# Causal product attention: the PSUM-to-SBUF copy of each chunk's product sums moves from the vector engine to the scalar engine

A Trainium2 kernel in raw Bass, reviewed for correctness before it was run.

## The reference

~~~python
import numpy as np
import jax
import jax.numpy as jnp
def _softmax(x, axis=-1):
    return jax.nn.softmax(x, axis=axis)
def _gelu(x):
    return jax.nn.gelu(x, approximate=True)
def _silu(x):
    return jax.nn.silu(x)
def _sigmoid(x):
    return jax.nn.sigmoid(x)
def _layernorm(x, axis=-1, eps=1e-05):
    m = jnp.mean(x, axis=axis, keepdims=True)
    v = jnp.var(x, axis=axis, keepdims=True)
    return (x - m) / jnp.sqrt(v + eps)
def _scatter_add(tgt, idx, src, axis=0):
    return tgt.at[idx].add(src)
def _segment_sum(src, seg, n):
    return jax.ops.segment_sum(src, seg, n)
kernel_name = 'mk_hybrid_d1_jaxref_r4_c8ff23'
def setup_inputs(seed: int=0):
    np.random.seed(seed)
    _w = jnp.asarray
    def _L0_attn_a_setup():
        import jax, jax.numpy as jnp
        import numpy as np
        from jax import lax
        BLOCKS = 16
        NUM_HEADS = 8
        KEY_DIM = 64
        WIDTH = 128
        D_MODEL = 512
        def _forward(x, conv_w, conv_b, wq, bq, wk, bk, wv, bv, wo, bo, proj_w, proj_b):
            N, T, D = x.shape
            xp = jnp.pad(x, ((0, 0), (2, 0), (0, 0)))
            qkv = lax.conv_general_dilated(xp, conv_w, window_strides=(1,), padding='VALID', dimension_numbers=('NWC', 'WIO', 'NWC')) + conv_b
            q, k, v = jnp.split(qkv, 3, axis=-1)
            block_len = T // BLOCKS
            qb = q.reshape(N * BLOCKS, block_len, WIDTH)
            kb = k.reshape(N * BLOCKS, block_len, WIDTH)
            vb = v.reshape(N * BLOCKS, block_len, WIDTH)
            qh = jnp.einsum('bsd,dhk->bshk', qb, wq) + bq
            kh = jnp.einsum('bsd,dhk->bshk', kb, wk) + bk
            vh = jnp.einsum('bsd,dhk->bshk', vb, wv) + bv
            scale = 1.0 / jnp.sqrt(jnp.asarray(KEY_DIM, qh.dtype))
            scores = jnp.einsum('bqhk,bshk->bhqs', qh * scale, kh)
            causal = jnp.tril(jnp.ones((block_len, block_len), bool))
            scores = jnp.where(causal[None, None], scores, jnp.asarray(-1000000000.0, scores.dtype))
            attn = jax.nn.softmax(scores, axis=-1)
            ctx = jnp.einsum('bhqs,bshk->bqhk', attn, vh)
            mha_out = jnp.einsum('bqhk,hko->bqo', ctx, wo) + bo
            mha_out = mha_out.reshape(N, T, WIDTH)
            out = mha_out @ proj_w + proj_b
            return out
        key = jax.random.key(seed)
        ks = jax.random.split(key, 8)
        N, T = (4, 1024)
        s = lambda *sh: 0.02
        x = jax.random.normal(ks[0], (N, T, D_MODEL), jnp.float32)
        conv_w = jax.random.normal(ks[1], (3, D_MODEL, 3 * WIDTH), jnp.float32) * 0.02
        conv_b = jnp.zeros((3 * WIDTH,), jnp.float32)
        wq = jax.random.normal(ks[2], (WIDTH, NUM_HEADS, KEY_DIM), jnp.float32) * 0.05
        wk = jax.random.normal(ks[3], (WIDTH, NUM_HEADS, KEY_DIM), jnp.float32) * 0.05
        wv = jax.random.normal(ks[4], (WIDTH, NUM_HEADS, KEY_DIM), jnp.float32) * 0.05
        bq = jnp.zeros((NUM_HEADS, KEY_DIM), jnp.float32)
        bk = jnp.zeros((NUM_HEADS, KEY_DIM), jnp.float32)
        bv = jnp.zeros((NUM_HEADS, KEY_DIM), jnp.float32)
        wo = jax.random.normal(ks[5], (NUM_HEADS, KEY_DIM, WIDTH), jnp.float32) * 0.05
        bo = jnp.zeros((WIDTH,), jnp.float32)
        proj_w = jax.random.normal(ks[6], (WIDTH, D_MODEL), jnp.float32) * 0.05
        proj_b = jnp.zeros((D_MODEL,), jnp.float32)
        return dict(x=x, conv_w=conv_w, conv_b=conv_b, wq=wq, bq=bq, wk=wk, bk=bk, wv=wv, bv=bv, wo=wo, bo=bo, proj_w=proj_w, proj_b=proj_b)
    _L0_attn_a_in = _L0_attn_a_setup()
    def _L0_attn_b_setup():
        import jax, jax.numpy as jnp
        import numpy as np
        HEADS = 16
        key = jax.random.key(seed)
        ks = jax.random.split(key, 5)
        B, T, D = (2, 512, 512)
        s = 0.02
        return {'x': jax.random.normal(ks[0], (B, T, D), dtype=jnp.float32), 'Wq': jax.random.normal(ks[1], (D, D), dtype=jnp.float32) * s, 'Wk': jax.random.normal(ks[2], (D, D), dtype=jnp.float32) * s, 'Wv': jax.random.normal(ks[3], (D, D), dtype=jnp.float32) * s, 'Wo': jax.random.normal(ks[4], (D, D), dtype=jnp.float32) * s}
    _L0_attn_b_in = _L0_attn_b_setup()
    def _L0_ffn_setup():
        import jax, jax.numpy as jnp
        import numpy as np
        RANK = 64
        SCALING = 1.0 / RANK
        TEMPERATURE = 1.0
        key = jax.random.key(seed)
        k_x, k_a, k_b, k_w = jax.random.split(key, 4)
        B_, S, D = (4, 512, 512)
        E, R, O = (8, RANK, 512)
        x = jax.random.normal(k_x, (B_, S, D), dtype=jnp.float32)
        A = jax.random.normal(k_a, (E, R, D), dtype=jnp.float32) * (1.0 / np.sqrt(D))
        Bw = jax.random.normal(k_b, (E, O, R), dtype=jnp.float32) * 0.02
        Wr = jax.random.normal(k_w, (E, D), dtype=jnp.float32) * (1.0 / np.sqrt(D))
        br = jnp.zeros((E,), dtype=jnp.float32)
        return {'x': x, 'A': A, 'B': Bw, 'Wr': Wr, 'br': br}
    _L0_ffn_in = _L0_ffn_setup()
    _d = {'L0_attn_a_x': _L0_attn_a_in['x'], 'L0_attn_a_conv_w': _L0_attn_a_in['conv_w'], 'L0_attn_a_conv_b': _L0_attn_a_in['conv_b'], 'L0_attn_a_wq': _L0_attn_a_in['wq'], 'L0_attn_a_bq': _L0_attn_a_in['bq'], 'L0_attn_a_wk': _L0_attn_a_in['wk'], 'L0_attn_a_bk': _L0_attn_a_in['bk'], 'L0_attn_a_wv': _L0_attn_a_in['wv'], 'L0_attn_a_bv': _L0_attn_a_in['bv'], 'L0_attn_a_wo': _L0_attn_a_in['wo'], 'L0_attn_a_bo': _L0_attn_a_in['bo'], 'L0_attn_a_proj_w': _L0_attn_a_in['proj_w'], 'L0_attn_a_proj_b': _L0_attn_a_in['proj_b'], 'L0_attn_b_Wq': _L0_attn_b_in['Wq'], 'L0_attn_b_Wk': _L0_attn_b_in['Wk'], 'L0_attn_b_Wv': _L0_attn_b_in['Wv'], 'L0_attn_b_Wo': _L0_attn_b_in['Wo'], 'L0_ffn_A': _L0_ffn_in['A'], 'L0_ffn_B': _L0_ffn_in['B'], 'L0_ffn_Wr': _L0_ffn_in['Wr'], 'L0_ffn_br': _L0_ffn_in['br']}
    _x0 = _d['L0_attn_a_x']
    _d['L0_attn_a_x'] = jax.random.normal(jax.random.fold_in(jax.random.key(seed), 1), (2, 2048, 512), dtype=_x0.dtype)
    del _x0
    return _d
def reference(L0_attn_a_x, L0_attn_a_conv_w, L0_attn_a_conv_b, L0_attn_a_wq, L0_attn_a_bq, L0_attn_a_wk, L0_attn_a_bk, L0_attn_a_wv, L0_attn_a_bv, L0_attn_a_wo, L0_attn_a_bo, L0_attn_a_proj_w, L0_attn_a_proj_b, L0_attn_b_Wq, L0_attn_b_Wk, L0_attn_b_Wv, L0_attn_b_Wo, L0_ffn_A, L0_ffn_B, L0_ffn_Wr, L0_ffn_br):
    def _L0_attn_a_ref(x, conv_w, conv_b, wq, bq, wk, bk, wv, bv, wo, bo, proj_w, proj_b):
        import jax, jax.numpy as jnp
        import numpy as np
        from jax import lax
        BLOCKS = 16
        NUM_HEADS = 8
        KEY_DIM = 64
        WIDTH = 128
        D_MODEL = 512
        def _forward(x, conv_w, conv_b, wq, bq, wk, bk, wv, bv, wo, bo, proj_w, proj_b):
            N, T, D = x.shape
            xp = jnp.pad(x, ((0, 0), (2, 0), (0, 0)))
            qkv = lax.conv_general_dilated(xp, conv_w, window_strides=(1,), padding='VALID', dimension_numbers=('NWC', 'WIO', 'NWC')) + conv_b
            q, k, v = jnp.split(qkv, 3, axis=-1)
            block_len = T // BLOCKS
            qb = q.reshape(N * BLOCKS, block_len, WIDTH)
            kb = k.reshape(N * BLOCKS, block_len, WIDTH)
            vb = v.reshape(N * BLOCKS, block_len, WIDTH)
            qh = jnp.einsum('bsd,dhk->bshk', qb, wq) + bq
            kh = jnp.einsum('bsd,dhk->bshk', kb, wk) + bk
            vh = jnp.einsum('bsd,dhk->bshk', vb, wv) + bv
            scale = 1.0 / jnp.sqrt(jnp.asarray(KEY_DIM, qh.dtype))
            scores = jnp.einsum('bqhk,bshk->bhqs', qh * scale, kh)
            causal = jnp.tril(jnp.ones((block_len, block_len), bool))
            scores = jnp.where(causal[None, None], scores, jnp.asarray(-1000000000.0, scores.dtype))
            attn = jax.nn.softmax(scores, axis=-1)
            ctx = jnp.einsum('bhqs,bshk->bqhk', attn, vh)
            mha_out = jnp.einsum('bqhk,hko->bqo', ctx, wo) + bo
            mha_out = mha_out.reshape(N, T, WIDTH)
            out = mha_out @ proj_w + proj_b
            return out
        return _forward(x, conv_w, conv_b, wq, bq, wk, bk, wv, bv, wo, bo, proj_w, proj_b)
    def _L0_attn_b_ref(x, Wq, Wk, Wv, Wo):
        import jax, jax.numpy as jnp
        import numpy as np
        HEADS = 16
        B, T, _ = x.shape
        H = HEADS
        Dh = Wq.shape[1] // H
        q = (x @ Wq).reshape(B, T, H, Dh)
        k = (x @ Wk).reshape(B, T, H, Dh)
        v = (x @ Wv).reshape(B, T, H, Dh)
        scores = jnp.einsum('bthd,bshd->bhts', q, k)
        mask = jnp.tril(jnp.ones((T, T), dtype=scores.dtype))
        scores = scores * mask
        attn = jax.nn.softmax(scores / T ** 0.5, axis=-1)
        out = jnp.einsum('bhts,bshd->bthd', attn, v).reshape(B, T, H * Dh)
        return out @ Wo
    def _L0_ffn_ref(x, A, B, Wr, br):
        import jax, jax.numpy as jnp
        import numpy as np
        RANK = 64
        SCALING = 1.0 / RANK
        TEMPERATURE = 1.0
        batch, seq, d = x.shape
        E, out_dim = (B.shape[0], B.shape[1])
        x_flat = x.reshape(-1, d)
        logits = (x_flat @ Wr.T + br) / TEMPERATURE
        probs = jax.nn.softmax(logits, axis=-1)
        expert_idx = jnp.argmax(probs, axis=-1)
        expert_weight = jnp.max(probs, axis=-1)
        h = jnp.einsum('nd,erd->ner', x_flat, A)
        y = jnp.einsum('ner,eor->neo', h, B) * SCALING
        sel = jnp.take_along_axis(y, expert_idx[:, None, None], axis=1)[:, 0, :]
        out_flat = sel * expert_weight[:, None]
        return out_flat.reshape(batch, seq, out_dim)
    x = L0_attn_a_x
    x = x + _L0_attn_a_ref(_layernorm(x, axis=-1), L0_attn_a_conv_w, L0_attn_a_conv_b, L0_attn_a_wq, L0_attn_a_bq, L0_attn_a_wk, L0_attn_a_bk, L0_attn_a_wv, L0_attn_a_bv, L0_attn_a_wo, L0_attn_a_bo, L0_attn_a_proj_w, L0_attn_a_proj_b)
    x = x + _L0_ffn_ref(_layernorm(x, axis=-1), L0_ffn_A, L0_ffn_B, L0_ffn_Wr, L0_ffn_br)
    x = x + _L0_attn_b_ref(_layernorm(x, axis=-1), L0_attn_b_Wq, L0_attn_b_Wk, L0_attn_b_Wv, L0_attn_b_Wo)
    x = x + _L0_ffn_ref(_layernorm(x, axis=-1), L0_ffn_A, L0_ffn_B, L0_ffn_Wr, L0_ffn_br)
    return x
_drawn_inputs = setup_inputs
def setup_inputs(seed=0):
    import zlib
    import numpy as np
    out = dict(_drawn_inputs(seed))
    spreads = {'L0_attn_a_conv_b': (0.0, 0.1),
     'L0_attn_a_bq': (0.0, 0.8),
     'L0_attn_a_bk': (0.0, 0.8),
     'L0_attn_a_bv': (0.0, 0.1),
     'L0_attn_a_bo': (0.0, 0.1),
     'L0_attn_a_proj_b': (0.0, 0.1),
     'L0_ffn_br': (0.0, 0.8)}
    factors = {'L0_attn_a_wq': 5.86,
     'L0_attn_a_wk': 5.723,
     'L0_attn_b_Wq': 8.0,
     'L0_attn_b_Wk': 8.0,
     'L0_ffn_A': 8.0,
     'L0_ffn_B': 8.0,
     'L0_ffn_Wr': 8.0}
    for name, (base, spread) in spreads.items():
        noise = np.random.default_rng([zlib.crc32(name.encode()), seed]).standard_normal(out[name].shape)
        drawn = base * np.exp(spread * noise) if base else spread * noise
        out[name] = jnp.asarray(drawn.astype(out[name].dtype))
    for name, factor in factors.items():
        out[name] = (out[name] * factor).astype(out[name].dtype)
    return out
~~~

## The kernel before

This version passed the check below.

Parts that the change does not touch are left out, as marked.

~~~python
import concourse.bass as bass
from concourse import mybir
from contextlib import ExitStack
fp32 = mybir.dt.float32
f32r = mybir.dt.float32r
ALU = mybir.AluOpType
ACT = mybir.ActivationFunctionType
AX = mybir.AxisListType
P = 128
D = 512
KT = D // P
TOKENS = 4096
BATCH = 2
T = TOKENS // BATCH
CHUNK = 512
TT = CHUNK // P
CHUNKS = TOKENS // CHUNK
EPS = 1e-5
TAPS = 3
HALO = TAPS - 1
A_HEADS, A_DIM, A_WIDTH = 8, 64, 128
PAIRS = A_HEADS // 2
A_SCALE = A_DIM ** -0.5
EXPERTS, RANK = 8, 64
B_HEADS, B_DIM = 16, 32
TQ = T // P
B_SCALE = T ** -0.5
BANKS = 8
BIG = 3.0e38
# ... lines 30 to 37 left out
class Weights:
# ... lines 39 to 46 left out
    def write_high(self, act, n):
        split, _, staged = self.parts[n]
        act.wait_ge(self.arrived[n], 16)
        act.activation(split.high[:], staged, ACT.Copy).then_inc(self.high_ready, 1)
    def write_low(self, dve, n):
        split, _, staged = self.parts[n]
# ... lines 53 to 56 left out
def load_weights(nc, weights, others=()):
    with ExitStack() as ctx:
        raw = [ctx.enter_context(nc.sbuf_tensor(f"{n}_raw", list(s.high.shape), fp32)) for n, _, s in weights]
        arrived = [ctx.enter_context(nc.semaphore(f"{n}_arrived")) for n, _, _ in weights]
        others_in = ctx.enter_context(nc.semaphore("others_in"))
        weight_high = ctx.enter_context(nc.semaphore("weight_high"))
# ... lines 63 to 72 left out
        def _(act):
            for (_, _, split), tile, sem in zip(weights, raw, arrived):
                act.wait_ge(sem, 16)
                act.activation(split.high[:], tile[:], ACT.Copy).then_inc(weight_high, 1)
        @block.vector
        def _(dve):
            for n, ((_, _, split), tile) in enumerate(zip(weights, raw)):
                dve.wait_ge(weight_high, n + 1)
                dve.tensor_tensor(split.low[:], tile[:], split.high[:].bitcast(fp32), ALU.subtract)
# ... lines 82 to 84 left out
class Norm:
    def __init__(self, nc, ctx, tag):
        def sbuf(name, shape):
            return ctx.enter_context(nc.sbuf_tensor(f"{name}_{tag}", shape, fp32))
        def sem(name):
            return ctx.enter_context(nc.semaphore(f"{name}_{tag}"))
# ... lines 91 to 152 left out
def tile(n):
    return slice(n * P, (n + 1) * P)
def conv_attention(nc, x_in, x_out, w):
    with ExitStack() as ctx:
        def sbuf(name, shape, dt=fp32):
            return ctx.enter_context(nc.sbuf_tensor(f"{name}_a", shape, dt))
        def sem(name):
            return ctx.enter_context(nc.semaphore(f"{name}_a"))
# ... lines 161 to 171 left out
        CONVS = ("v", "q", "k")
        of_conv = {"q": 0, "k": 1, "v": 2}
        W_Q, W_K, W_V, W_LAST = 3, 4, 5, 7
        CONSTANTS = [
# ... lines 176 to 206 left out
        banks = ctx.enter_context(nc.psum_tensor("banks_a", [P, BANKS, CHUNK], fp32))
# ... lines 208 to 216 left out
        RING = 6
# ... lines 218 to 308 left out
        def _(pe):
            def convolve(c, taps):
                out = banks[:, conv_bank[c], :]
                for s in taps:
                    for k in range(KT):
                        last = product(
                            pe, out, conv[of_conv[c]], xT, (slice(None), s * KT + k),
                            (slice(None), k, slice(s, s + CHUNK)), s == 0 and k == 0, s == TAPS - 1 and k == KT - 1,
                        )
                if s == TAPS - 1:
                    last.then_inc(conv_filled, 1)
            def heads(out, weight, j, of):
                product(pe, out, weight, qkv[of], (slice(None), tile(j)), slice(None), True, True).then_inc(bank_filled, 1)
            pe.wait_ge(identity_loaded, 16)
            pe.wait_ge(norm.xn_ready, 1)
            for k in range(KT):
                turn(pe, banks[:, k, :], norm.xn, tile(k), identity).then_inc(bank_filled, 1)
            pe.wait_ge(drained_by_dve, KT)
            for n, c in enumerate(CONVS):
                weights.wait(pe, n)
                if n == 2:
# ... lines 330 to 336 left out
            def step(i, last):
# ... lines 338 to 350 left out
                def scores(j):
                    if j == 0:
                        await_drained(by_act, 0)
                    else:
                        needs(by_act, ("k", j))
                    for h, out in enumerate(fill(("s", j, 0), ("s", j, 1))):
                        rows = slice(64 * h, 64 * h + 64)
                        for t in range(TT):
                            done = pe.matmul(
                                out[:, tile(t)], qh[j % 2][rows, tile(t)], kh[j % 2][rows, tile(t)], start=True, stop=True
                            )
                        done.then_inc(bank_filled, 1)
# ... lines 363 to 366 left out
                def turn_probs(j):
                    outs = fill(("t", j, 0), ("t", j, 1))
                    for h in range(2):
                        pe.wait_ge(probs_ready, 2 * PAIRS * i + 2 * j + h + 1)
                        turn(pe, outs[h], probs[j % 2][h], slice(0, P), identity).then_inc(bank_filled, 1)
                def contexts(j):
                    (out,) = fill(("c", j))
# ... lines 374 to 376 left out
                    for t in range(TT):
                        for h in range(2):
                            rows = slice(64 * h, 64 * h + 64)
                            done = pe.matmul(
                                out[rows, tile(t)], vh[:, t, j * P + 64 * h : j * P + 64 * h + 64], probsT[h][:, tile(t)],
                                start=True, stop=True,
                            )
# ... lines 384 to 397 left out
                for t in range(TT):
                    (out,) = fill(("v", t))
                    product(pe, out, qkv[2], wv, (slice(None), tile(t)), slice(None), True, True).then_inc(bank_filled, 1)
                queries_and_keys(1)
                convolve_next("v", 0)
# ... lines 403 to 424 left out
                for j in range(PAIRS):
                    if j == PAIRS - 1:
                        needs(by_dve, ("c", j))
                    elif j == 0:
                        needs(by_dve, ("c", PAIRS - 2))
                    done = product(pe, out, wo, ctxT, (slice(None), j), (slice(None), j), j == 0, j == PAIRS - 1)
                done.then_inc(bank_filled, 2)
                if not last:
# ... lines 433 to 435 left out
                for t in range(TT):
                    (out,) = fill(("o", t))
                    product(pe, out, mixT, proj, (slice(None), tile(t)), slice(None), True, True).then_inc(bank_filled, 1)
            all_steps(pe, step)
        @block.scalar
        def _(act):
            act.wait_ge(halo_cleared, 2)
            act.wait_ge(constants_loaded, 16 * len(CONSTANTS))
            def turned_high(chunk, filled, bank):
                act.activation(
                    xT.high[:, :, 0:HALO], xT.high[:, :, CHUNK:].bitcast(fp32), ACT.Copy, scale=keep[:, bass.ds(chunk, 1)]
                ).then_inc(halo_high, 1)
                act.wait_ge(halo_high, chunk + 1)
                for k in range(KT):
                    act.wait_ge(bank_filled, filled(k))
                    act.activation(xT.high[:, k, HALO:], bank(k), ACT.Copy).then_inc(high_ready, 1)
            def conv_to_high(c, chunk):
                of = of_conv[c]
# ... lines 454 to 457 left out
            def drain(filled, out, bank, bias=None):
                act.wait_ge(bank_filled, filled)
                if bias is None:
                    act.activation(out, bank, ACT.Copy).then_inc(drained_by_act, 1)
                else:
                    act.activation(out, bank, ACT.Identity, bias=bias).then_inc(drained_by_act, 1)
            turned_high(0, lambda k: k + 1, lambda k: banks[:, k, :])
            for n, c in enumerate(CONVS):
                weights.write_high(act, n)
            conv_to_high("v", 0)
# ... lines 468 to 520 left out
        def _(dve):
# ... lines 522 to 542 left out
            turned_low(0, lambda k: k + 1, lambda k: banks[:, k, :])
            for n, c in enumerate(CONVS):
                weights.write_low(dve, n)
            conv_to_low("v", 0)
# ... lines 547 to 609 left out
class Experts:
    def __init__(self, nc, ctx, w):
        def sbuf(name, shape, dt=fp32):
            return ctx.enter_context(nc.sbuf_tensor(f"{name}_e", shape, dt))
        def sem(name):
            return ctx.enter_context(nc.semaphore(f"{name}_e"))
# ... lines 616 to 632 left out
def routed_experts(nc, x_in, x_out, experts, tag, load_experts):
    with ExitStack() as ctx:
        def sbuf(name, shape, dt=fp32):
            return ctx.enter_context(nc.sbuf_tensor(f"{name}_{tag}", shape, dt))
        def sem(name):
            return ctx.enter_context(nc.semaphore(f"{name}_{tag}"))
# ... lines 639 to 653 left out
        banks = ctx.enter_context(nc.psum_tensor(f"banks_{tag}", [P, BANKS, CHUNK], fp32))
# ... lines 655 to 657 left out
        X_BANKS, HT_BANKS, OUT_BANKS, H_BANKS, LOGITS = (0, 1, 2, 3), (4, 5, 6, 0), (1, 2, 3, 1), (4, 5, 6, 4), 7
        BEFORE, TILES = 2 * KT, 4 * KT
        GATE_STEPS = 10
# ... lines 661 to 706 left out
        def _(pe):
# ... lines 708 to 720 left out
            def four_tiles(bank_of, left, right, reused):
                for t in range(TT):
                    if t == TT - 1:
                        pe.wait_ge(bank_drained, reused)
                    for k in range(KT):
                        last = product(
                            pe, banks[:, bank_of[t], :], left, right, (slice(None), k, tile(t)), (slice(None), k),
                            k == 0, k == KT - 1,
                        )
# ... lines 730 to 762 left out
        def _(act):
            def high(n, bank, out):
                act.wait_ge(bank_filled, n + 1)
                act.activation(out, banks[:, bank, :], ACT.Copy).then_inc(high_ready, 1)
            def exponentials(chunk):
                act.wait_ge(gate_steps, GATE_STEPS * chunk + 4)
# ... lines 769 to 856 left out
def project_qkv(nc, x_in, qT, kT, v, w):
    with ExitStack() as ctx:
        def sbuf(name, shape, dt=fp32):
            return ctx.enter_context(nc.sbuf_tensor(f"{name}_p", shape, dt))
        def sem(name):
            return ctx.enter_context(nc.semaphore(f"{name}_p"))
# ... lines 863 to 871 left out
        banks = ctx.enter_context(nc.psum_tensor("banks_p", [P, BANKS, CHUNK], fp32))
# ... lines 873 to 875 left out
        SPLITS = 12
        HEAD_PAIRS = B_HEADS // 2
        CHUNKS_PER_SEQUENCE = T // CHUNK
# ... lines 879 to 914 left out
        def _(pe):
            with pe.Fori(0, CHUNKS) as i:
# ... lines 917 to 923 left out
                for at, weight in ((Q0, weights[0]), (K0, weights[1])):
                    for m in range(KT):
                        out = fill(at + m, X0 + KT - 1)
                        for k in range(KT):
                            last = product(pe, out, weight, xT, (slice(None), k, tile(m)), (slice(None), k), k == 0, k == KT - 1)
                        last.then_inc(bank_filled, 1)
                for t in range(TT):
                    out = fill(V0 + t)
                    for k in range(KT):
                        last = product(pe, out, xT, weights[2], (slice(None), k, tile(t)), (slice(None), k), k == 0, k == KT - 1)
                    last.then_inc(bank_filled, 1)
        @block.scalar
        def _(act):
            with act.Fori(0, CHUNKS) as i:
                for at, split, done in ((X0, xT, None), (Q0, outT[0], queries_stored), (K0, outT[1], keys_stored)):
                    if done is not None:
                        act.wait_ge(done, 2 * KT * 16 * i)
                    for k in range(KT):
                        act.wait_ge(bank_filled, TILES * i + at + k + 1)
                        act.activation(split.high[:, k, :], banks[:, (at + k) % BANKS, :], ACT.Copy).then_inc(high_ready, 1)
        @block.vector
        def _(dve):
# ... lines 946 to 962 left out
HEAD_PAIRS = B_HEADS // 2
PAIR_DIM = 2 * B_DIM
WITH_SUM = B_DIM + 1
def sum_later_values(nc, v, later, w):
    with ExitStack() as ctx:
        def sbuf(name, shape, dt=fp32):
            return ctx.enter_context(nc.sbuf_tensor(f"{name}_s", shape, dt))
        def sem(name):
            return ctx.enter_context(nc.semaphore(f"{name}_s"))
# ... lines 972 to 976 left out
        banks = ctx.enter_context(nc.psum_tensor("banks_s", [P, BANKS, D], fp32))
# ... lines 978 to 1009 left out
        def _(pe):
            pe.wait_ge(constants_loaded, 16)
            pe.wait_ge(ones_set, 2)
            with pe.Fori(0, BATCH) as b:
                pe.wait_ge(values_loaded, 16 * TQ * (b + 1))
                for n, t in enumerate(reversed(range(TQ))):
                    if n > 0:
                        pe.wait_ge(rest_ready, (TQ - 1) * b + n)
# ... lines 1018 to 1021 left out
        def _(act):
            with act.Fori(0, BATCH) as b:
                act.wait_ge(stored, 16 * TQ * b)
                for n, t in enumerate(reversed(range(TQ))):
                    act.wait_ge(bank_filled, TQ * b + n + 1)
                    act.activation(sums[:, t, :], banks[:, n % BANKS, :], ACT.Copy).then_inc(bank_drained, 1)
def causal_product_attention(nc, qT, kT, v, later, context, w):
    with ExitStack() as ctx:
        def sbuf(name, shape, dt=fp32):
            return ctx.enter_context(nc.sbuf_tensor(f"{name}_b", shape, dt))
        def sem(name):
            return ctx.enter_context(nc.semaphore(f"{name}_b"))
        ROWS = 3 * B_DIM
        PEAK_ROW = ROWS
        QC = T // CHUNK
        GPAIRS = BATCH * HEAD_PAIRS
        units = [(c, j) for c in range(QC) for j in range(TT * c + TT)]
        UNITS = len(units)
        pieces = [(h, i, k) for h in range(2) for i in range(TQ) for k in range(i // TT + 1)]
        PIECES = len(pieces)
        LAG = 3
        PIECE_TO = 36
        PEAKS_AT = PIECE_TO + 1
        TURN_LAG = 3
        KEPT = 5
        DIAGONALS = TQ
        ends = [sum(TT * d + TT for d in range(c + 1)) - 1 for c in range(QC)]
        NORM_STEPS = 2
        def pieces_at(u):
# ... lines 1051 to 1056 left out
        keys = [sbuf(f"keys{e}", [P, 2, T], f32r) for e in range(2)]
        values = [sbuf(f"values{e}", [P, TQ, 2, WITH_SUM]) for e in range(2)]
        later_values = sbuf("later_values", [P, TQ, 2, WITH_SUM])
        counts = sbuf("counts", [P, TQ])
        later_part = [sbuf(f"later_part{e}", [P, TQ, 2, WITH_SUM]) for e in range(2)]
        exps = [sbuf(f"exps{n}", [P, 2, CHUNK]) for n in range(KEPT)]
        identity = sbuf("identity", [P, P])
# ... lines 1064 to 1070 left out
        later_weight = sbuf("later_weight", [P, 2, TQ])
        sumsT = sbuf("sumsT", [P, CHUNK])
        numerator = sbuf("numerator", [P, TT, 2, WITH_SUM])
        over_sum = sbuf("over_sum", [P, TT, 2])
        out = sbuf("out", [P, TQ, 2, B_DIM])
        banks = ctx.enter_context(nc.psum_tensor("banks_b", [P, BANKS, CHUNK], fp32))
        SCORES, PRODUCTS = 2, 6
        constants_loaded, constants_set, counts_loaded = sem("constants_loaded"), sem("constants_set"), sem("counts_loaded")
        counts_set = sem("counts_set")
        queries_loaded = [[sem(f"queries_loaded{e}{c}") for c in range(QC)] for e in range(2)]
        keys_loaded = [[sem(f"keys_loaded{e}{c}") for c in range(QC)] for e in range(2)]
        values_loaded, later_loaded = sem("values_loaded"), sem("later_loaded")
        piece_filled, piece_taken, peaks_taken, peaks_negated = sem("piece_filled"), sem("piece_taken"), sem("peaks_taken"), sem("peaks_negated")
        peaks_turned, peaks_copied, peak_rows_loaded = sem("peaks_turned"), sem("peaks_copied"), sem("peak_rows_loaded")
        later_weight_ready, later_part_ready = sem("later_weight_ready"), sem("later_part_ready")
        scores_filled, exp_done, diagonal_masked = sem("scores_filled"), sem("exp_done"), sem("diagonal_masked")
        products_done, sums_copied, chunk_turned, norm_steps, chunk_out = (
            sem("products_done"), sem("sums_copied"), sem("chunk_turned"), sem("norm_steps"), sem("chunk_out"))
        stored, blocks_masked = sem("stored"), sem("blocks_masked")
        block = ctx.enter_context(nc.Block())
        PARTS = 3
        VALUE_LOADS = 2
        TAIL = LAG + TURN_LAG + 1
        def for_pairs(engine, at, rounds=(GPAIRS - 2) // 2):
            def step(e, g, first=False):
                for u in range(UNITS):
                    if u < TAIL and not first:
                        at(1 - e, g - 1, UNITS + u)
                    at(e, g, u)
            step(0, 0, first=True)
# ... lines 1101 to 1105 left out
            for u in range(TAIL):
                at(1, GPAIRS - 1, UNITS + u)
        def is_last(g):
            return isinstance(g, int) and g == GPAIRS - 1
# ... lines 1110 to 1119 left out
        def _(sp):
# ... lines 1121 to 1123 left out
            def load_chunk(e, g, c, tiles, view, done, halves):
                for n, half in enumerate(halves):
                    sp.dma_start(
                        tiles[e][n * B_DIM : (n + 1) * B_DIM, :, c * CHUNK : (c + 1) * CHUNK].bitcast(fp32),
# ... lines 1128 to 1149 left out
            for e in range(2):
                for c in range(QC):
                    load_queries(e, e, c)
                    load_keys(e, e, c)
# ... lines 1154 to 1156 left out
            def at(e, g, u):
                if u == LAG and not is_last(g):
                    wait_for(sp, products_done, UNITS * g)
                    sp.wait_ge(later_part_ready, g + 1)
                    load_values(1 - e, g + 1)
                if u == PEAKS_AT and not is_last(g):
                    load_peak_rows(1 - e, g + 1)
                if not isinstance(g, int) or g < GPAIRS - 2:
                    for c in range(QC):
                        if u == ends[c] + 1:
                            sp.wait_ge(scores_filled, UNITS * g + ends[c] + 1)
                            load_queries(e, g + 2, c)
                        if u == ends[QC - 2] + 1 + TT * (c + 1):
                            sp.wait_ge(scores_filled, UNITS * g + ends[QC - 2] + 1 + TT * (c + 1))
                            load_keys(e, g + 2, c)
                if u == UNITS + LAG + TURN_LAG:
                    sp.wait_ge(chunk_out, QC * (g + 1))
                    sp.dma_start(
                        context[g, :, :].rearrange("(t p) c -> p t c", p=P), out[:].rearrange("p t h c -> p t (h c)")
# ... lines 1176 to 1179 left out
        def _(pool):
            for e in range(2):
                pool.memset(values[e][:, :, :, B_DIM:], 1.0).then_inc(constants_set, 1)
            pool.memset(sumsT[:], 0.0).then_inc(constants_set, 1)
            pool.memset(piece_peaks[:], 0.0).then_inc(constants_set, 1)
            for e in range(2):
# ... lines 1186 to 1194 left out
            def weigh_later(e, g):
                pool.wait_ge(later_loaded, 16 * VALUE_LOADS * (g + 1))
                pool.wait_ge(later_weight_ready, g + 1)
                pool.tensor_tensor(
                    later_part[e][:], later_values[:],
                    later_weight[:].rearrange("p h (t a) -> p t h a", a=1).broadcast_to([P, TQ, 2, WITH_SUM]), ALU.mult,
                ).then_inc(later_part_ready, 1)
            weigh_later(0, 0)
            def at(e, g, u):
                if u < UNITS and is_diagonal(u):
                    pool.wait_ge(exp_done, UNITS * g + u + 1)
                    corner = exps[u % KEPT][:, :, 0:P]
                    pool.tensor_tensor(
                        corner, corner, since[:].rearrange("p (a q) -> p a q", a=1).broadcast_to([P, 2, P]), ALU.mult
                    ).then_inc(diagonal_masked, 1)
                if u == PEAKS_AT and not is_last(g):
                    wait_for(pool, chunk_out, QC * g)
                    weigh_later(1 - e, g + 1)
            for_pairs(pool, at)
        @block.tensor
        def _(pe):
# ... lines 1216 to 1224 left out
                wait_for(pe, piece_taken, PIECES * g + n - 1)
                width = min(CHUNK, P * (i + 1) - CHUNK * k)
                pe.matmul(
                    banks[:, n % 2, 0:width], queries[e][0:ROWS, h, tile(i)],
                    keys[e][0:ROWS, h, CHUNK * k : CHUNK * k + width], start=True, stop=True,
                ).then_inc(piece_filled, 1)
            def turn_peaks(g):
                pe.wait_ge(peaks_negated, g + 1)
                pe.transpose(banks[0 : 2 * TQ, 0, 0:P], minus_peaks[:].bitcast(fp32), identity[:]).then_inc(peaks_turned, 1)
            for n in range(PIECES):
                piece(0, 0, n)
            turn_peaks(0)
            def turn_sums(g, c):
                pe.wait_ge(sums_copied, QC * g + c + 1)
                for t in range(TT):
                    last = pe.transpose(banks[:, PRODUCTS + c % 2, tile(t)], sumsT[:, tile(t)], identity[:])
                last.then_inc(chunk_turned, 1)
            def scores(e, g, u):
                c, j = units[u]
                if u == 0:
                    pe.wait_ge(peak_rows_loaded, 32 * (g + 1))
                wait_for(pe, exp_done, UNITS * g + u - 1)
                q0 = query_start(c, j)
                width = CHUNK * (c + 1) - q0
                for h in range(2):
                    last = pe.matmul(
                        banks[:, SCORES + 2 * (u % 2) + h, 0:width], keys[e][0 : ROWS + 1, h, tile(j)],
                        queries[e][0 : ROWS + 1, h, q0 : q0 + width], start=True, stop=True,
                    )
                last.then_inc(scores_filled, 1)
            def products(e, g, u):
                c, j = units[u]
                pe.wait_ge(exp_done, UNITS * g + u + 1)
                if u == 0:
                    pe.wait_ge(values_loaded, 16 * VALUE_LOADS * (g + 1))
                if is_diagonal(u):
                    pe.wait_ge(diagonal_masked, DIAGONALS * g + diagonals(u))
                if j == 0:
                    wait_for(pe, chunk_out, QC * g + c - 1)
                width = CHUNK * (c + 1) - query_start(c, j)
                for h in range(2):
                    last = pe.matmul(
                        banks[64 * h : 64 * h + WITH_SUM, PRODUCTS + c % 2, CHUNK - width :], values[e][:, j, h, :],
                        exps[u % KEPT][:, h, 0:width], start=j == 0, stop=j == TT * c + TT - 1,
                    )
                last.then_inc(products_done, 1)
            def at(e, g, u):
                for c, end in enumerate(ends):
                    if u == end + LAG + TURN_LAG:
                        turn_sums(g, c)
                next_pieces = [] if u >= UNITS or is_last(g) else list(pieces_at(u))
                for n in next_pieces[:1]:
                    piece(1 - e, g + 1, n)
                if u == PEAKS_AT and not is_last(g):
                    turn_peaks(g + 1)
                if u < UNITS:
                    scores(e, g, u)
                for n in next_pieces[1:2]:
                    piece(1 - e, g + 1, n)
                if LAG <= u < UNITS + LAG:
                    products(e, g, u - LAG)
                for n in next_pieces[2:]:
                    piece(1 - e, g + 1, n)
            for_pairs(pe, at)
        @block.scalar
        def _(act):
            def copy_peaks(g):
                act.wait_ge(peaks_turned, g + 1)
                wait_for(act, peak_rows_loaded, 32 * g)
                act.activation(minus_peaks_T[:], banks[0 : 2 * TQ, 0, 0:P], ACT.Copy).then_inc(peaks_copied, 1)
                wait_for(act, later_part_ready, g)
                act.activation(
                    later_weight[:].rearrange("p h t -> p (h t)"), minus_peaks[:].bitcast(fp32), ACT.Exp, scale=B_SCALE
                ).then_inc(later_weight_ready, 1)
            copy_peaks(0)
            def at(e, g, u):
                if u >= UNITS:
                    return
                c, j = units[u]
                act.wait_ge(scores_filled, UNITS * g + u + 1)
                wait_for(act, products_done, UNITS * g + u + 1 - KEPT)
                width = CHUNK * (c + 1) - query_start(c, j)
                bank = SCORES + 2 * (u % 2)
                act.activation(
                    exps[u % KEPT][:, :, 0:width], banks[:, bank : bank + 2, 0:width], ACT.Exp, scale=B_SCALE
                ).then_inc(exp_done, 1)
                if u == PEAKS_AT and not is_last(g):
                    copy_peaks(g + 1)
            for_pairs(act, at)
        @block.vector
        def _(dve):
            dve.wait_ge(constants_set, 7)
            dve.wait_ge(constants_loaded, 16 * 3)
            def take_piece(g, n):
                h, i, k = pieces[n]
                before = min(CHUNK, P * i - CHUNK * k)
                dve.wait_ge(piece_filled, PIECES * g + n + 1)
                if before:
                    last = dve.tensor_reduce(piece_peaks[:, h, i, k : k + 1], banks[:, n % 2, 0:before], AX.X, ALU.max)
                if k == i // TT and before:
                    last = dve.tensor_tensor_reduce(
                        scratch[n % 2][:], banks[:, n % 2, before : before + P], upto[:], 1.0, -BIG, ALU.mult, ALU.max,
                        piece_peaks[:, h, i, 4:5],
                    )
                elif k == i // TT:
                    dve.tensor_tensor(scratch[n % 2][:], banks[:, n % 2, 0:P], upto[:], ALU.mult).then_inc(blocks_masked, 1)
                    dve.wait_ge(blocks_masked, 2 * QC * g + h * QC + k + 1)
                    last = dve.tensor_reduce(piece_peaks[:, h, i, 4:5], scratch[n % 2][:], AX.X, ALU.max)
                last.then_inc(piece_taken, 1)
            def finish_peaks(g):
                dve.wait_ge(piece_taken, PIECES * (g + 1))
                dve.tensor_reduce(peaks[:], piece_peaks[:], AX.X, ALU.max).then_inc(peaks_taken, 1)
                dve.wait_ge(peaks_taken, g + 1)
                wait_for(dve, later_weight_ready, g)
                dve.tensor_scalar(
                    minus_peaks[:], peaks[:].rearrange("p h t -> p (h t)"), -1.0, None, ALU.mult
                ).then_inc(peaks_negated, 1)
            for n in range(PIECES):
                take_piece(0, n)
            finish_peaks(0)
            def copy_sums(g, c):
                dve.wait_ge(products_done, UNITS * g + ends[c] + 1)
                wait_for(dve, chunk_turned, QC * g + c)
                for h in range(2):
                    rows = slice(64 * h, 64 * h + WITH_SUM)
                    last = dve.tensor_copy(sumsT[rows, :], banks[rows, PRODUCTS + c % 2, :])
                last.then_inc(sums_copied, 1)
            def normalise(e, g, c):
                done = QC * g + c
                if c == 0:
                    dve.wait_ge(later_part_ready, g + 1)
                    wait_for(dve, stored, 16 * g)
                dve.wait_ge(chunk_turned, done + 1)
                dve.tensor_tensor(
                    numerator[:],
                    banks[:, PRODUCTS + c % 2, :].rearrange("p (t h c) -> p t h c", h=2, c=64)[:, :, :, 0:WITH_SUM],
                    later_part[e][:, TT * c : TT * c + TT, :, :], ALU.add,
                ).then_inc(norm_steps, 1)
                dve.wait_ge(norm_steps, NORM_STEPS * done + 1)
                dve.reciprocal(over_sum[:], numerator[:, :, :, B_DIM]).then_inc(norm_steps, 1)
                dve.wait_ge(norm_steps, NORM_STEPS * done + 2)
                dve.tensor_tensor(
                    out[:, TT * c : TT * c + TT, :, :], numerator[:, :, :, 0:B_DIM],
                    over_sum[:].rearrange("p t (h a) -> p t h a", a=1).broadcast_to([P, TT, 2, B_DIM]), ALU.mult,
                ).then_inc(chunk_out, 1)
            def at(e, g, u):
                if u < UNITS and not is_last(g):
                    for n in pieces_at(u):
                        take_piece(g + 1, n)
                    if u == PIECE_TO - 1:
                        finish_peaks(g + 1)
                for c, end in enumerate(ends):
                    if u == end + LAG + 1:
                        copy_sums(g, c)
                    if u == end + LAG + TURN_LAG:
                        normalise(e, g, c)
            for_pairs(dve, at)
def project_context(nc, context, x_in, x_out, w):
    with ExitStack() as ctx:
        def sbuf(name, shape, dt=fp32):
            return ctx.enter_context(nc.sbuf_tensor(f"{name}_o", shape, dt))
        def sem(name):
            return ctx.enter_context(nc.semaphore(f"{name}_o"))
        wo = Split(sbuf, "Wo", [P, KT, D])
        identity = sbuf("identity", [P, P])
        load_weights(nc, [("Wo", w["Wo"].rearrange("(k p) n -> p k n", p=P), wo)], [(identity[:], w["identity"])])
        mixed = [sbuf(f"mixed{e}", [P, TT, D]) for e in range(2)]
        result = [sbuf(f"result{e}", [P, TT, D]) for e in range(2)]
        mixedT = Split(sbuf, "mixedT", [P, KT, CHUNK])
        banks = ctx.enter_context(nc.psum_tensor("banks_o", [P, BANKS, CHUNK], fp32))
        bank_filled, high_ready, bank_drained = sem("bank_filled"), sem("high_ready"), sem("bank_drained")
        context_loaded = [sem(f"context_loaded{e}") for e in range(2)]
        residual_loaded = [sem(f"residual_loaded{e}") for e in range(2)]
        stored = [sem(f"stored{e}") for e in range(2)]
        X0, OUT0, TILES = 0, 4, 8
        block = ctx.enter_context(nc.Block())
        ROUNDS = CHUNKS // 2
        ROUNDS_PER_SEQUENCE = ROUNDS // BATCH
        @block.sync
        def _(sp):
            with sp.Fori(0, BATCH) as b:
                with sp.Fori(0, ROUNDS_PER_SEQUENCE) as c:
                    r = b * ROUNDS_PER_SEQUENCE + c
                    for e in range(2):
                        sp.wait_ge(bank_filled, TILES * 2 * r)
                        for t in range(TT):
                            sp.dma_start(
                                mixed[e][:, t, :].rearrange("p (g c) -> p g c", c=PAIR_DIM),
                                context[
                                    bass.ds(b * HEAD_PAIRS, HEAD_PAIRS), bass.ds(c * 2 * CHUNK + e * CHUNK + t * P, P), :
                                ].rearrange("g p c -> p g c"),
                            ).then_inc(context_loaded[e], 16)
                        sp.wait_ge(stored[e], 16 * r)
                        sp.dma_start(
                            result[e][:], x_in[bass.ds(r * 2 * CHUNK + e * CHUNK, CHUNK), :].rearrange("(t p) d -> p t d", p=P)
                        ).then_inc(residual_loaded[e], 16)
        @block.gpsimd
        def _(pool):
            with pool.Fori(0, ROUNDS) as r:
                for e in range(2):
                    pool.wait_ge(bank_drained, TILES * 2 * r + TILES * (e + 1))
                    pool.dma_start(
                        x_out[bass.ds(r * 2 * CHUNK + e * CHUNK, CHUNK), :].rearrange("(t p) d -> p t d", p=P), result[e][:]
                    ).then_inc(stored[e], 16)
            for e in range(2):
                pool.wait_ge(stored[e], 16 * ROUNDS)
        @block.tensor
        def _(pe):
            with pe.Fori(0, ROUNDS) as r:
                for e in range(2):
                    at = r * (2 * TILES) + e * TILES
                    pe.wait_ge(context_loaded[e], 16 * TT * (r + 1))
                    for k in range(KT):
                        pe.wait_ge(bank_drained, at)
                        turn(pe, banks[:, X0 + k, :], mixed[e], tile(k), identity).then_inc(bank_filled, 1)
                    for t in range(TT):
                        pe.wait_ge(bank_drained, at + KT)
                        for k in range(KT):
                            last = product(
                                pe, banks[:, OUT0 + t, :], mixedT, wo, (slice(None), k, tile(t)), (slice(None), k),
                                k == 0, k == KT - 1,
                            )
                        last.then_inc(bank_filled, 1)
        @block.scalar
        def _(act):
            with act.Fori(0, ROUNDS) as r:
                for e in range(2):
                    for k in range(KT):
                        act.wait_ge(bank_filled, r * (2 * TILES) + e * TILES + k + 1)
                        act.activation(mixedT.high[:, k, :], banks[:, X0 + k, :], ACT.Copy).then_inc(high_ready, 1)
        @block.vector
        def _(dve):
# ... lines 1457 to 1469 left out
def hybrid_block(nc, w, x, out):
    def scratch(name, shape):
        return nc.dram_tensor(name, shape, fp32, kind="Internal").ap()
# ... lines 1473 to 1484 left out
def kernel(**inputs):
# ... lines 1486 to 1490 left out
    arrays = {
# ... lines 1492 to 1511 left out
        "keep": np.tile((np.arange(CHUNKS) % (T // CHUNK) > 0).astype(np.float32), (P, 1)),
# ... lines 1513 to 1520 left out
    dram = {n: nc.dram_tensor(n, x.shape, mybir.dt.from_np(x.dtype), kind="ExternalInput").ap() for n, x in arrays.items()}
    out = nc.dram_tensor("out", [TOKENS, D], fp32, kind="ExternalOutput").ap()
# ... lines 1523 to 1526 left out
~~~

## The change

The vector engine in `causal_product_attention` takes peak pieces, copies the finished product sums out of PSUM and normalises each chunk. This version gives the sums copy to the scalar engine, as two `ACT.Copy` activations per chunk at the same schedule slot, `u == end + LAG + 1`. The waits on `products_done` and `chunk_turned` and the increment of `sums_copied` keep their values. The vector engine is left with pieces, peaks and normalisation.

~~~diff
--- before.py
+++ after.py
@@ -1296,9 +1296,19 @@
                 act.activation(
                     later_weight[:].rearrange("p h t -> p (h t)"), minus_peaks[:].bitcast(fp32), ACT.Exp, scale=B_SCALE
                 ).then_inc(later_weight_ready, 1)
             copy_peaks(0)
+            def copy_sums(g, c):
+                act.wait_ge(products_done, UNITS * g + ends[c] + 1)
+                wait_for(act, chunk_turned, QC * g + c)
+                for h in range(2):
+                    rows = slice(64 * h, 64 * h + WITH_SUM)
+                    last = act.activation(sumsT[rows, :], banks[rows, PRODUCTS + c % 2, :], ACT.Copy)
+                last.then_inc(sums_copied, 1)
             def at(e, g, u):
+                for c, end in enumerate(ends):
+                    if u == end + LAG + 1:
+                        copy_sums(g, c)
                 if u >= UNITS:
                     return
                 c, j = units[u]
                 act.wait_ge(scores_filled, UNITS * g + u + 1)
@@ -1341,15 +1351,8 @@
                 ).then_inc(peaks_negated, 1)
             for n in range(PIECES):
                 take_piece(0, n)
             finish_peaks(0)
-            def copy_sums(g, c):
-                dve.wait_ge(products_done, UNITS * g + ends[c] + 1)
-                wait_for(dve, chunk_turned, QC * g + c)
-                for h in range(2):
-                    rows = slice(64 * h, 64 * h + WITH_SUM)
-                    last = dve.tensor_copy(sumsT[rows, :], banks[rows, PRODUCTS + c % 2, :])
-                last.then_inc(sums_copied, 1)
             def normalise(e, g, c):
                 done = QC * g + c
                 if c == 0:
                     dve.wait_ge(later_part_ready, g + 1)
@@ -1373,10 +1376,8 @@
                         take_piece(g + 1, n)
                     if u == PIECE_TO - 1:
                         finish_peaks(g + 1)
                 for c, end in enumerate(ends):
-                    if u == end + LAG + 1:
-                        copy_sums(g, c)
                     if u == end + LAG + TURN_LAG:
                         normalise(e, g, c)
             for_pairs(dve, at)
 def project_context(nc, context, x_in, x_out, w):
~~~

## The check

The check is the build for the chip, then a run in the instruction-level simulator with its race detector on. The run must end, and the outputs must be finite and agree with the reference within bounds. The ways it can end:

A. it passes
B. a data race: two accesses to the same memory (SBUF, PSUM or DRAM) that nothing orders, a PSUM bank conflict among them
C. a semaphore race: a wait that different increments can meet, or an increment or clear that is not ordered with a wait and can change what the wait sees
D. deadlock or hang: instructions wait on each other for ever, whether the build finds the cycle, the simulator stops, or the run times out
E. NaN or inf turns up in an output or on the way
F. wrong values: finite, but they differ from the reference by more than the check allows
G. a read of memory that was never written or still holds another tile's data, or an access out of bounds
H. the build refuses the kernel: no space, an operand or instruction that the hardware rules do not allow, or a check of the builder such as low-precision accumulation
I. the chip stops the program with an error

## The review, before the run

Constants: UNITS = 40, ends = [3, 11, 23, 39], LAG = TURN_LAG = 3, QC = 4, GPAIRS = 16. The scalar engine copies at u = 7, 15, 27 and 43. The last of these falls in the tail, before the next pair's u = 3.

**Deadlock.** At u = 7 the copy waits for `products_done` 40g+4. PE issues that product at u = 6 and it needs only exponentials up to unit 4. The other copies wait for products at PE steps 14, 26 and 42, each one step earlier. `turn_sums` runs at end+6 and needs the copy from end+4. `chunk_turned` ≥ 4g+c comes from PE steps 5 (tail), 9, 17 and 29, all earlier. The early `return` for u ≥ UNITS comes after the new loop, so chunk 3 is copied, including in the final tail. No cycle.

**sumsT.** Pool clears it, and the scalar engine never waits on `constants_set`. The order still holds: DVE waits for 7, then `peaks_negated`, PE `peaks_turned`, and ACT in `copy_peaks(0)`. Reuse is held by `wait_for(act, chunk_turned, QC * g + c)`. Safe.

**PSUM banks 6 and 7.** The copy of chunk c reads bank 6 + c%2 after its products. The next chunk writes the other bank. Chunk c+2 waits on `chunk_out`, and `turn_sums` waits on `sums_copied`. DVE and ACT never share a bank unordered. Safe.

**Semaphores.** `sums_copied` has one producer, four increments per pair, and matches PE's `QC * g + c + 1`. Safe.

**Shapes and numerics.** Partitions 0–32 and 64–96, fp32 to fp32. `ACT.Copy` is already used beside `ACT.Exp` on this engine. The first product of a chunk covers all 512 columns, so nothing unwritten is read.

**Orderings the DVE copy supplied.** This deserves the least trust. `numerator` is one buffer. The third step of `normalise` reads it and increments only `chunk_out`. The first step of the next `normalise` overwrites it after waiting, for c > 0, only on `chunk_turned`.

Before, `copy_sums` stood between the two on DVE. Its `sums_copied` went to PE and came back as `chunk_turned`, which proved that the earlier DVE read had finished. Now `sums_copied` comes from ACT and proves nothing about DVE beyond what ACT's earlier waits cover.

Another path usually covers it. PE's first product of chunk c+1 waits for `chunk_out` ≥ 4g+c, which means `normalise(g, c-1)` is complete. It is issued at end+4, before `turn_sums(g, c)` at end+6. For c = 3 the next pair's first product does the same, with 4(g+1)-1 = 4g+3.

The last pair has no successor. For g = 15 the largest `chunk_out` that PE awaits is 60+3-1 = 62. `normalise(15, 2)` brings it to 63, and nothing waits for 63 before `normalise(15, 3)` writes `numerator`. `take_piece` is skipped because `is_last(g)`, so no piece handshake helps. SP's wait for 64 comes afterwards. Only DVE program order separates the read from the write.

`over_sum` is safe, because its writer first waits on the new `norm_steps`, incremented after the old read in DVE order.

Does program order suffice? In-order streaming makes this write-after-read harmless in values, but the detector may want a semaphore. The code suggests that it does. `scratch[n % 2]` doubles an output that is mostly thrown away, which lets the piece handshake cover same-engine reuse. `act.wait_ge(halo_high, chunk + 1)` guards a scalar-engine read of `xT.high[:, :, CHUNK:]` against that engine's own later writes. The Trainium skill's VectorE page says that the drain between DVE operations is no data-visibility fence. It measures read-after-write only, so some doubt remains.

The likely first failure is a report on `numerator` between the last pair's chunks 2 and 3. A DVE wait on `chunk_out` ≥ `done` before the first step would close it.

Chances: A 0.33, B 0.58, C 0.02, D 0.03, E 0.005, F 0.01, G 0.01, H 0.01, I 0.005.

Forecast: B

## The result

The version failed with a data race.

~~~text
RaceCondition: Single-core race (core 0)
WRITE(numerator_b) without proper synchronization with prior op READ(numerator_b) which is DVE instruction #3395, but this WRITE is only synchronized with DVE instructions through #3394.
Prior Instruction I-9755 : DVE TensorTensor wait:S[norm_steps_b]>=126 out=[dt.float32@out_b_set+512:[[1024, 128], [1, 256]]] in=[dt.float32@numerator_b_set:[[264, 128], [33, 8], [1, 32]], dt.float32@over_sum_b_set:[[8, 128], [1, 8], [0, 32]]] op=AluOpType.mult  update:S[chunk_out_b]++1
Current Instruction I-9757 : DVE TensorTensor wait:S[chunk_turned_b]>=64 out=[dt.float32@numerator_b_set:[[264, 128], [1, 264]]] in=[dt.float32@banks_b_set+3584:[[4096, 128], [64, 8], [1, 33]], dt.float32@later_part1_b_set+792:[[1056, 128], [1, 264]]] op=AluOpType.add  update:S[norm_steps_b]++1
~~~

## The repair

A later version passed the same check. Against the failing version:

~~~diff
--- before.py
+++ after.py
@@ -1351,18 +1351,19 @@
                 ).then_inc(peaks_negated, 1)
             for n in range(PIECES):
                 take_piece(0, n)
             finish_peaks(0)
             def normalise(e, g, c):
                 done = QC * g + c
                 if c == 0:
                     dve.wait_ge(later_part_ready, g + 1)
                     wait_for(dve, stored, 16 * g)
+                wait_for(dve, chunk_out, done)
                 dve.wait_ge(chunk_turned, done + 1)
                 dve.tensor_tensor(
                     numerator[:],
                     banks[:, PRODUCTS + c % 2, :].rearrange("p (t h c) -> p t h c", h=2, c=64)[:, :, :, 0:WITH_SUM],
                     later_part[e][:, TT * c : TT * c + TT, :, :], ALU.add,
                 ).then_inc(norm_steps, 1)
                 dve.wait_ge(norm_steps, NORM_STEPS * done + 1)
                 dve.reciprocal(over_sum[:], numerator[:, :, :, B_DIM]).then_inc(norm_steps, 1)
                 dve.wait_ge(norm_steps, NORM_STEPS * done + 2)
~~~

## Why

**The fault.** `numerator` is a single buffer. The last step of `normalise` reads it and increments only `chunk_out`. The first step of the next `normalise` overwrites it after `dve.wait_ge(chunk_turned, done + 1)`. After the change, nothing that this wait rests on shows that the earlier read has finished, in one trip of the kernel.

**Which trip.** The message can be decoded with the code's own arithmetic. The prior instruction waits for `norm_steps` 126 = 2 × 62 + 2, so `done` is 62, which is g = 15, c = 2. Its output offset agrees: `out` at +512 is 4·2·64 elements. The current instruction waits for `chunk_turned` 64, so `done` is 63, which is g = 15, c = 3. Its offsets agree too: +3584 is bank 7, and `later_part1` +792 is 12·66. This is the last pair's `normalise` for chunk 2 followed by chunk 3.

**Why the old version was ordered.** `copy_sums` ran on the vector engine, after the read for chunk 2. Its `sums_copied` increment went to `turn_sums` on PE and returned as `chunk_turned`. The detector counts a prefix of DVE instructions ("only synchronized with DVE instructions through #3394"), so that round trip carried the earlier read with it. With the copy on the scalar engine, the same round trip no longer carries that read by itself.

**Why only the last pair.** Elsewhere `wait_for(pe, chunk_out, QC * g + c - 1)`, met by the first product of the following chunk, replaces the lost path. For c < 3 that product is issued at step end+4, and `turn_sums` for chunk c follows at end+6. For c = 3 of an earlier pair, the next pair's first product does it at u = 3, before the turn at u = 5. The awaited value is then 4g + c, which means that `normalise(g, c-1)` is complete.

After chunk 3 of pair 15 no chunk follows. The largest value PE awaits is 60 + 3 − 1 = 62, and `normalise(15, 2)` brings the count to 63. Piece handshakes do not help either, because `is_last(g)` skips `take_piece`. DVE's own waits reach as far as the reciprocal before the read, through `norm_steps` 126. That fits the gap of one between #3394 and #3395, if #3394 is the reciprocal; the numbering itself is not shown.

**The repair.** One line does it: `wait_for(dve, chunk_out, done)` before the first step. Since `chunk_out` has one increment per `normalise`, the value `done` is reached exactly when the preceding `normalise` has finished its third step, the read of `numerator`. At `done` = 63 it waits for the increment that I-9755 makes.

It is a cure: a completion wait between reader and writer, not a suppression. It cannot add a deadlock, because the awaited increment belongs to an earlier instruction of the same engine. In the other trips after the first it repeats an order that already held. The shown repair changes nothing else, and the copy stays on the scalar engine.

**Not settled.** One report is shown, so the run does not prove that it was the only unordered pair. The later version's pass shows that none remained that the check objects to. The body of `wait_for` is among the left-out lines, and its treatment of `done` = 0 is known only from passing runs: the version before already called it with 0, as in `wait_for(dve, chunk_turned, QC * g + c)` for g = 0, c = 0. Whether the move gained time is not shown.

## On a chip

Harm on a chip is not established; only the checker is seen to object. The Trainium skill's VectorE page measures stale results for a same-engine read after a write without a semaphore, but shows no case of a later instruction's write overtaking an earlier instruction's read. By the code, the overwrite also waits for PE to finish the products and the turn of chunk 3, well after the turn of chunk 2 that starts the earlier `normalise`, so an overlap looks unlikely, though no semaphore excludes it.

## The review in hindsight

The forecast was right, in letter, buffer, pair and chunks. The deciding step was to ask what the removed code had ordered besides its own data: "Now `sums_copied` comes from ACT and proves nothing about DVE beyond what ACT's earlier waits cover." It then did not stop at the substitute path through `chunk_out`, but followed it to the trip with no successor: "the largest `chunk_out` that PE awaits is 60+3-1 = 62."

The remaining doubt was whether the detector accepts program order for a write after a read on one engine. The review settled that by reading existing habits in the code, such as the doubled `scratch` and the `halo_high` wait, and kept 0.33 for a pass. The run confirms that it does not accept it here. The proposed guard, a DVE wait on `chunk_out` ≥ `done`, is the line that the later version has. No real flaw shows.

## What to carry to other kernels

When an instruction moves to another engine, list the orders that its old place gave to buffers it never touches: a semaphore it increments also vouched, in this detector's count, for the earlier compute instructions of its old engine (a DMA issued from that engine completes separately). For each single buffer reused on one engine, find the wait that proves the last read finished, since this race detector did not take program order on the vector engine for a write after a read here. If a neighbouring trip's wait supplies that proof, check the last trip, where there is no successor to supply it.
